# A change to a kernel

A Trainium2 kernel in raw Bass. Each change is traced through the code before it is run; then its result is given, and at the end why.

## The inputs

From the reference program:

~~~python
kernel_name = 'mk_gnn_resnorm_d4_gnn_r32_5e09a2'
~~~

The reference program's inputs, by name, type and shape:

~~~text
x: float32 [3125, 128]
src: int32 [50000]
dst: int32 [50000]
edge_attr_128: float32 [50000, 128]
L0_gnn_u: float32 [1, 64]
L0_gnn_W1a: float32 [256, 256]
L0_gnn_b1a: float32 [256]
L0_gnn_W1b: float32 [256, 256]
L0_gnn_b1b: float32 [256]
L0_gnn_W2a: float32 [384, 256]
L0_gnn_b2a: float32 [256]
L0_gnn_W2b: float32 [256, 128]
L0_gnn_b2b: float32 [128]
L1_gnn_W1: float32 [128, 128]
L1_gnn_att_src1: float32 [4, 32]
L1_gnn_att_dst1: float32 [4, 32]
L1_gnn_b1: float32 [128]
L1_gnn_W2: float32 [128, 128]
L1_gnn_att_src2: float32 [1, 128]
L1_gnn_att_dst2: float32 [1, 128]
L1_gnn_b2: float32 [128]
L2_gnn_Ws0: float32 [128, 256]
L2_gnn_Wn0: float32 [128, 256]
L2_gnn_b0: float32 [256]
L2_gnn_Ws1: float32 [256, 256]
L2_gnn_Wn1: float32 [256, 256]
L2_gnn_b1: float32 [256]
L2_gnn_Ws2: float32 [256, 128]
L2_gnn_Wn2: float32 [256, 128]
L2_gnn_b2: float32 [128]
L3_gnn_mlp_w: float32 [128, 128]
L3_gnn_mlp_b: float32 [128]
L3_gnn_scale: float32 [128]
~~~

## The kernel

This version passes the check below. Parts that the changes do not touch are left out, as marked.

~~~python
from contextlib import ExitStack
import concourse.bass as bass
from concourse import mybir
F32 = mybir.dt.float32
BF16 = mybir.dt.bfloat16
I32 = mybir.dt.int32
ALU = mybir.AluOpType
ACT = mybir.ActivationFunctionType
AX_X = mybir.AxisListType.X
P = 128
N_NODES, N_EDGES, D = 3125, 50000, 128
NB = -(-N_EDGES // P)
NT = 26
NODES = NT * P
S = NB + NT - 1
G = 4
PAIRS = 4
UNROLL = 4
NG = S // G
CH = 98
NCH = 4
BCH = S // 4
# ... lines 23 to 30 stand in the diff
EPS = 1e-5
HEADS = 4
assert NG % (2 * PAIRS) == 0 and NG % UNROLL == 0 and UNROLL % 2 == 0 and S % (2 * G) == 0 and NCH * CH >= NB and NCOL * COLS == NODES and S <= 512 and NT * P > N_NODES + 1
assert all(n > LAG + 1 and NB + RING_FIRST[k] <= 16 * n * G for k, n in RING_GROUPS.items())
# ... lines 35 to 41 left out
    at, out = 0, {}
# ... lines 43 to 46 left out
W_AT, W_COLS = offsets({k: c * n for k, (c, n) in WEIGHTS.items()})
B_AT, B_COLS = offsets(BIAS_ROWS)
R_AT, R_COLS = offsets(SPREAD_ROWS)
# ... lines 50 to 56 stand in the diff
          ("sh1", 16, "act"), ("p2", 7, "act"), ("out2", 7, "dve"), ("last", 14, "act")]
FILLS = [(name, u, who) for name, n, who in STAGES for u in range(n)]
FIRST_FILL = {name: [f[0] for f in FILLS].index(name) for name, _, _ in STAGES}
RING = 4
TABLE_PARTS = 4
# ... lines 62 to 77 left out
RING_COUNT = ring_counts()
def program(nc, edges_i, src_blocks, ea_blocks, x_rows, xT_in, wpack, bpack, rpack, out):
    with ExitStack() as ctx:
        def sb(name, shape, dt=F32):
            return ctx.enter_context(nc.sbuf_tensor(name, shape, dt))
        def sem(name):
# ... lines 84 to 89 stand in the diff
        x_sb = sb("x_sb", [P, NT, D])
        xT = sb("xT", [P, NODES])
        h_sb = sb("h_sb", [P, NT, D + 2 * HEADS])
        y_sb = sb("y_sb", [P, NT, D])
        w_sb = sb("w_sb", [P, W_COLS])
        b_sb = sb("b_sb", [1, B_COLS])
        r_sb = sb("r_sb", [P, R_COLS])
        ident = sb("ident", [P, P])
# ... lines 98 to 101 left out
        part = sb("part", [P, 1])
        src_idx = sb("src_idx", [P, S + 2 * G], I32)
        dst_rel = sb("dst_rel", [P, S])
        last_rel = sb("last_rel", [P, S])
        tile_i = sb("tile_i", [1, S], I32)
# ... lines 107 to 112 stand in the diff
        Wc = sb("Wc", [P, 2, 256])
        bc = sb("bc", [1, 256])
        gcat = {"gat1": sb("gcat1", [P, D + 2 * HEADS]), "gat2": sb("gcat2", [P, D + 2])}
# ... lines 116 to 121 stand in the diff
        idx_stage = sb("idx_stage", [P, PAIRS, 2 * G], I32)
        rows = sb("rows", [P, 2, G, 256])
        onehot = sb("onehot", [P, 2, G, P])
        ea_sb = sb("ea_sb", [P, 2, G, P])
        s_run = sb("s_run", [P, 2, G * P])
        w_run = sb("w_run", [P, 2, G * P])
        flat = big[:, :, :].rearrange("p a n -> p (a n)")
        def part_of_big(at, n):
            return flat[:, at:at + n]
        lo = 3 * NODES
        MLP_RING = lo - RING_FIRST["mlp"] * ROW["mlp"]
# ... lines 133 to 145 left out
        edges_f = part_of_big(2048, 2048).rearrange("p (k c e) -> p k c e", k=4, c=NCH)
# ... lines 147 to 152 left out
        chunk_part = part_of_big(7150, NCH)
        key = part_of_big(7155, 1)
        last_f = part_of_big(7160, S)
        tile_col = part_of_big(7580, 4)
# ... lines 157 to 162 stand in the diff
            return part_of_big(at, NT * SUMS[k]).rearrange("p (t f) -> p t f", t=NT)
        spare = big[:, 2, :]
        node_sums = ps[:, 0:7, :].rearrange("p a n -> p (a n)")[:, 0:NODES].rearrange("p (t f) -> p t f", t=NT)
        slot_f = {"mlp": ea_sb[0:1, 0, :, :].rearrange("p g e -> p (g e)")[:, 0:S], "sage": s_run[0:1, 0, 0:S]}
# ... lines 167 to 201 left out
        sel_ready, cols_moved, rows_moved, tables_ready, rows_ready, rows_stored = (
            sem("sel_ready"), sem("cols_moved"), sem("rows_moved"), sem("tables_ready"), sem("rows_ready"),
            sem("rows_stored"))
        dve_link, act_link = sem("dve_link"), sem("act_link")
        fill_done, read_by = sem("fill_done"), {"act": sem("read_by_act"), "dve": sem("read_by_dve")}
        table_written = sem("table_written")
        acc_zeroed = sem("acc_zeroed")
# ... lines 209 to 222 left out
        totals_bounded, totals_inverted = sem("totals_bounded"), sem("totals_inverted")
# ... lines 224 to 226 left out
        ring_filled = [sem(f"ring_filled{q}") for q in range(max(RING_GROUPS.values()))]
# ... lines 228 to 232 left out
        onehot_ready, summed, accumulated = sem("onehot_ready"), sem("summed"), sem("accumulated")
        ea_loaded = [sem("ea_loaded0"), sem("ea_loaded1")]
# ... lines 235 to 239 left out
        dst_terms_ready = sem("dst_terms_ready")
        rel_ready, taken, logit_ready, logit_turned = (
            sem("rel_ready"), sem("taken"), sem("logit_ready"), sem("logit_turned"))
# ... lines 243 to 248 stand in the diff
            return isinstance(x, int) and x < n
        def slots(eng, slot, tail, head=2, tiles_of=None, ways=2):
# ... lines 251 to 266 left out
        def step_values(eng_type, ints, g, top, groups=1):
            return nc.values_load_multi_w_load_instructions(
                ints[0:1, bass.ds(g * G, groups * G)], engines=(eng_type,), min_val=0, max_val=top,
                skip_runtime_bounds_check_because="the merge path, counted on the chip, stays in the grid")[1]
        def step_ints(eng_type, ints, g, top):
# ... lines 272 to 282 stand in the diff
        def sums_before(k):
            return G * NG * sum(p in SUMMED_ON_DVE for p in PASSES[:PASSES.index(k)])
        block = ctx.enter_context(nc.Block())
        @block.sync
        def _(sp):
            sp.dma_start(edges_in[0:CH, :], edges_i).then_inc(edges_loaded, 16)
            sp.dma_start(xT[:, :], xT_in).then_inc(x_loaded, 16)
            def write_parts(to, rows_sb, per, ready):
                units = packs(per)
                for i in range(TABLE_PARTS):
                    lo, hi = (-(-len(units) * k // TABLE_PARTS) for k in (i, i + 1))
                    tiles = slice(units[lo][0], units[hi - 1][-1] + 1)
                    sp.wait_ge(*ready(hi - 1))
                    sp.dma_start(to[:, tiles, :], rows_sb[:, tiles, :]).then_inc(table_written, 16)
# ... lines 297 to 304 left out
            def load_ea(g, b, freed, at):
                if not early(g, 2):
                    sp.wait_ge(freed, at + g - 1)
                for j, blk in enumerate(step_values(mybir.EngineType.SP, block_i, g, NB - 1)):
                    sp.dma_start(ea_sb[:, b, j, :], ea_blocks[bass.ds(blk, 1), :, :].rearrange("o p e -> p (o e)"))\
                      .then_inc(ea_loaded[b], 16)
# ... lines 311 to 317 left out
            sp.wait_ge(sel_ready, 1)
            sp.wait_ge(slots_ready, 1)
            slots(sp, lambda g, b: load_ea(g, b, edge_product, 0), 0)
            def softmax_rows(k):
                n, heads = SOFTMAX[k]
                sp.wait_ge(rows_stored, 128)
                sp.wait_ge(acc_zeroed, PASSES.index(k) + 1)
                def slot(s, b):
                    if has(s, 1):
                        if not early(s, 3):
                            sp.wait_ge(rise_ready, n * NG + s - 2)
                        load_rows_of(neg_rows, neg_b, neg_loaded, s - 1, 1 - b)
                    if has(s):
                        if not heads:
                            load_ea(s, b, taken, n * NG)
                        else:
                            if not early(s, 2):
                                sp.wait_ge(rel_ready, n * NG + s - 1)
                            load_rows_of(rel_rows, rel_b, rel_loaded, s, b)
                slots(sp, slot, 1, head=4)
            write_table("gat1", h_sb[:, :, 0:ROW["gat1"]], "h1", 3)
            softmax_rows("gat1")
# ... lines 340 to 349 stand in the diff
                sp.wait_ge(x_ready, 3 * NPACK + u + 1)
                at = slice(tiles[0], min(tiles[-1] + 1, full))
                if at.start < at.stop:
                    sp.dma_start(out_tiles[:, at, :], x_sb[:, at, :]).then_inc(out_written, 16)
            sp.dma_start(out[full * P:N_NODES, :], x_sb[0:N_NODES - full * P, full, :]).then_inc(out_written, 16)
            sp.wait_ge(out_written, 16 * (1 + -(-full // 4)))
        @block.gpsimd
        def _(pool):
            pool.iota(iota_i[:, :], pattern=[[1, S]], base=0, channel_multiplier=0).then_inc(iotas_ready, 1)
            pool.iota(part_i[:, :], pattern=[[0, 1]], base=0, channel_multiplier=1).then_inc(iotas_ready, 1)
            pool.wait_ge(src_ready, 1)
            def gather_pass(k, *freed):
                to, loaded = [rows[:, 0], rows[:, 1]], gathered
                n = len(to)
                staged = loads_before(k) // (NG // 2) * (NG // 2 + 1)
                def stage(pair, to):
                    pool.tensor_copy(idx_stage[:, to, :], src_idx[:, bass.ds(pair * 2 * G, 2 * G)])\
                        .then_inc(idx_staged, 1)
                def pair(p, par, peeled):
                    for b in range(2):
                        if not (peeled and p * 2 < n):
                            for read, read_at in freed:
                                pool.wait_ge(read, read_at + p * 2 + b - (n - 1))
                        if b == 0:
                            pool.wait_ge(idx_staged, staged + p + 1)
                            pool.sem_inc(pool_tick, 1)
                        else:
                            stage(p + 1, (par + 1) % PAIRS)
                        for j in range(G):
                            pool.indirect_dma_start(
                                to[(2 * par + b) % n][:, j, 0:ROW[k]], None, table[k],
                                bass.IndirectOffsetOnAxis(idx_stage[:, par, b * G + j:b * G + j + 1], 0))\
                                .then_inc(loaded[(2 * par + b) % n], 16)
                pool.wait_ge(table_written, 16 * TABLE_PARTS * (PASSES.index(k) + 1))
                if staged:
                    pool.wait_ge(idx_staged, staged)
                stage(0, 0)
                for p in range(PAIRS):
                    pair(p, p, True)
                with pool.Fori(1, NG // (2 * PAIRS)) as i:
                    for p in range(PAIRS):
                        pair(i * PAIRS + p, p, False)
            def gather_blocks(k, freed, at, lag):
                ring, n = ring_of(k), RING_GROUPS[k]
                pool.wait_ge(table_written, 16 * TABLE_PARTS * (PASSES.index(k) + 1))
                for j in range(NBG):
                    if j >= n:
                        pool.wait_ge(freed, at + j - n + lag)
                    for block in range(j * G, min((j + 1) * G, NB)):
                        if k == "mlp" and block == n * G - RING_FIRST[k]:
                            pool.wait_ge(slots_ready, 1)
                        pool.indirect_dma_start(
                            ring[:, (block + RING_FIRST[k]) % (n * G), :], None, table[k],
                            bass.IndirectOffsetOnAxis(src_block[:, block:block + 1], 0))\
                            .then_inc(ring_filled[j % n], 16)
            pool.wait_ge(src_loaded, 16)
            gather_blocks("mlp", pre_ready, 0, LAG)
            gather_pass("gat1", (leak_ready, 0), (taken, 0))
            gather_pass("gat2", (leak_ready, NG), (taken, NG))
# ... lines 409 to 415 stand in the diff
            for c in range(NCH):
                mm = pe.matmul(ps[0:NT - 1, 0, 0:1], below[0:CH, c, 0:NT - 1], ones[0:CH, 0:1],
                               start=(c == 0), stop=(c == NCH - 1))
# ... lines 419 to 428 left out
            def row_products(name, per, width, terms, bias, wait_for=None):
                for u, tiles in enumerate(packs(per)):
                    bank = fill(name, u)
# ... lines 432 to 441 left out
            def column_products(name, terms_of):
                for c in range(NCOL):
                    at = slice(c * COLS, (c + 1) * COLS)
                    for m in range(2):
                        bank = fill(name, 2 * c + m)
# ... lines 447 to 450 left out
            def turn_rows(name, of, ready, before=0):
                for u, tiles in enumerate(packs(4)):
                    bank = fill(name, u)
# ... lines 454 to 479 left out
            for m in range(2):
                bank = fill("Wc", m)
# ... lines 482 to 485 left out
            bank = fill("Wc", 2)
# ... lines 487 to 497 left out
            def edge_products(g):
                if g >= 2:
                    pe.wait_ge(elu_ready, g - 1)
                pe.wait_ge(ea_loaded[g % 2], 16 * G * (g // 2 + 1))
# ... lines 502 to 504 left out
            def sum_hidden(g):
                pe.wait_ge(elu_ready, g + 1)
                pe.wait_ge(onehot_ready, g + 1)
                for j in range(G):
                    if g:
                        pe.wait_ge(accumulated, G * (g - 1) + j + 1)
# ... lines 511 to 521 left out
            for m in range(2):
                for u, tiles in enumerate(packs(4)):
                    bank = fill("mT", 7 * m + u)
# ... lines 525 to 527 left out
            for u, tiles in enumerate(packs(4)):
                bank = fill("flag", u)
# ... lines 530 to 544 left out
            def softmax_pass(k):
# ... lines 546 to 589 left out
                def wait_for_maxima(x):
                    pe.wait_ge(max_ready, at + x + 1)
                    pe.wait_ge(dst_terms_ready, min(at + x + 3, at + NG) if isinstance(x, int) else at + x + 3)
# ... lines 593 to 618 left out
                def finish(x, b):
                    pe.wait_ge(turned_ready, at + x + 1)
                    pe.wait_ge(onehot_ready, all_at + x + 1)
                    for j in range(G):
                        if not early(x, 1) and j % 2 == 0:
                            pe.wait_ge(accumulated, sums_before(k) + G * (x - 1) + j + 2)
                        mm = pe.matmul(ps[:, 6 + j // 2, (j % 2) * 256:(j % 2) * 256 + width], onehot[:, b, j, :],
                                       turned[:, b, j, 0:width], start=True, stop=True)
                    mm.then_inc(summed, 1)
# ... lines 628 to 651 left out
            def sum_pass(k):
# ... lines 653 to 655 left out
                for g in range(NG):
                    b = g % 2
                    tiles = step_ints(mybir.EngineType.PE, tile_i, g, NT - 1)
                    slots_of = step_ints(mybir.EngineType.PE, slot_i["sage"], g, RING_GROUPS[k] * G - 1)
                    blocks = min(g, NBG - 1)
                    pe.wait_ge(ring_filled[blocks % RING_GROUPS[k]], RING_COUNT[k, blocks])
                    pe.wait_ge(onehot_ready, all_at + g + 1)
                    def row(j, half):
                        return ring[:, bass.ds(slots_of[j], 1), half * P:(half + 1) * P].rearrange("p o f -> p (o f)")
                    for j in range(G):
                        to = node_sums[:, bass.ds(tiles[j], 1), :].rearrange("p o f -> p (o f)")
                        mm = pe.matmul(to, onehot[:, b, j, :], row(j, 0), start=False, stop=False, skip_group_check=True)
                    if k == "sage1":
                        if g:
                            pe.wait_ge(accumulated, sums_before(k) + G * g)
# ... lines 671 to 676 stand in the diff
            pe.wait_ge(sums_read, NPACK)
            turn_rows("aT", lambda t: y_sb[:, t, :], agg_scaled)
            pe.wait_ge(read_by["act"], fills_read(FIRST_FILL["sh0"], "act"))
# ... lines 680 to 686 left out
            for c in range(NCOL):
                at = slice(c * COLS, (c + 1) * COLS)
                for m in range(2):
                    bank = fill("sh1", 2 * c + m)
                    pe.matmul(bank[:, 0:COLS], weight("Ws1", 0, m * P, P), big[:, 4, at], start=True, stop=False)
                    for t in range(at.start // P, -(-at.stop // P)):
                        lo, hi = max(at.start, t * P), min(at.stop, (t + 1) * P)
# ... lines 694 to 699 left out
            pe.wait_ge(read_by["act"], fills_read(FIRST_FILL["out2"], "act"))
            sum_pass("sage2")
            pe.wait_ge(sums_read, 3 * NPACK)
# ... lines 703 to 709 stand in the diff
                for i, t in enumerate(tiles):
                    mm = pe.transpose(bank[:, i * P:(i + 1) * P], y_sb[:, t, :], ident[:, :])
                mm.then_inc(fill_done, 1)
                bank = fill("last", 2 * u + 1)
# ... lines 714 to 720 left out
        def _(act):
            links = [0]
            def link(ins):
                links[0] += 1
                ins.then_inc(act_link, 1)
                act.wait_ge(act_link, links[0])
# ... lines 727 to 736 left out
            def copy_rows(name, per, width, to, func=ACT.Copy):
                for u, tiles in enumerate(packs(per)):
                    bank = filled(name, u)[:, 0:len(tiles) * width].rearrange("p (t f) -> p t f", f=width)
                    act.activation(to[:, tiles[0]:tiles[-1] + 1, 0:width], bank, func).then_inc(read_by["act"], 1)
            def copy_turned(name, to):
                for u, tiles in enumerate(packs(4)):
                    bank = filled(name, u)
# ... lines 744 to 747 left out
            def square_distances(k, x, b, values):
                if not early(x, 2):
                    act.wait_ge(summed, base[k] + x - 1)
                for j in range(G):
                    ins = act.activation(onehot[:, b, j, :], iota[:, 0:P], ACT.Square,
                                         bias=values[:, bass.ds(x * G + j, 1)], scale=-1.0)
                ins.then_inc(squares_ready, 1)
            def mark_edges(nth, x, b):
                act.wait_ge(squares_ready, SQUARED.index(nth) * NG + x + 1)
                act.activation(onehot[:, b], onehot[:, b], ACT.Relu, bias=ones[:, 0:1], scale=-1.0)\
                   .then_inc(onehot_ready, 1)
            act.wait_ge(rows_ready, 1)
            for q in range(4):
                act.dma_start(neg_rows[q * BCH:(q + 1) * BCH, :], row_b[0:BCH, q, 0, :]).then_inc(rows_stored, 16)
                act.dma_start(rel_rows[q * BCH:(q + 1) * BCH, :], row_b[0:BCH, q, 1, :]).then_inc(rows_stored, 16)
            act.wait_ge(rows_stored, 128)
            mean = sum_rows("mlp")
            zeros = ones[:, 0:1].unsqueeze(2).to_broadcast([P, NT, SUMS["mlp"]])
            act.activation(mean, zeros, ACT.Copy, scale=0.0).then_inc(acc_zeroed, 1)
            def exponentials_of_hidden(g):
                act.wait_ge(pre_ready, g + 1)
# ... lines 769 to 772 left out
                act.activation(halves[g % 2], halves[g % 2], ACT.Exp, scale=-1.0).then_inc(parts_ready, 1)
# ... lines 774 to 788 left out
            def low_exp(u):
                act.wait_ge(hid0_parts, 2 * u + 1)
                act.activation(neg_node(u % 4), neg_node(u % 4), ACT.Exp, scale=-1.0).then_inc(hid0_parts, 1)
            for c in range(NCOL):
                for m in range(2):
                    u = 2 * c + m
                    bank = filled("hid0", u)
# ... lines 796 to 812 left out
            def softmax_pass(k):
                n, heads = SOFTMAX[k]
                at = n * NG
                extra = 2 * heads if heads else D
                def make_logits(x, b):
                    act.wait_ge(leak_ready, at + x + 1)
                    if not early(x, 2):
                        act.wait_ge(logit_turned, at + x - 1)
                    terms = leaks[:, b, 1, 0:G * heads].rearrange("p (g h) -> p g h", g=G).unsqueeze(2)\
                        .to_broadcast([P, G, D // heads, heads])
                    act.activation(logit[:, b, :].rearrange("p (g f h) -> p g f h", g=G, h=heads), terms, ACT.Copy)\
                       .then_inc(logit_ready, 1)
                def copy_turned_sums(x, b):
                    act.wait_ge(turn_done, at + x + 1)
                    if not early(x, 2):
                        act.wait_ge(summed, base[k] + x - 1)
                    act.activation(turned[:, b, :, 0:D], ps[:, 4, :].rearrange("p (g f) -> p g f", g=G), ACT.Copy)
                    at_5 = b * G * extra if heads else 0
                    act.activation(turned[:, b, :, D:D + extra],
                                   ps[:, 5, at_5:at_5 + G * extra].rearrange("p (g f) -> p g f", g=G), ACT.Copy)\
                       .then_inc(turned_ready, 1)
                def exponentials(x, b):
                    act.wait_ge(rise_ready, at + x + 1)
                    if not early(x, 2):
                        act.wait_ge(run_ready, at + x - 1)
                    act.activation(gaps[:, b, 0, :], rise[:, b, :], ACT.Relu).then_inc(gaps_split, 1)
                    act.activation(gaps[:, b, 1, :], rise[:, b, :], ACT.Relu, scale=-1.0).then_inc(gaps_split, 1)
                    act.wait_ge(gaps_split, 2 * (at + x + 1))
                    act.activation(gaps[:, b], gaps[:, b], ACT.Exp, scale=-1.0).then_inc(exp_ready, 1)
                def slot(s, b):
                    if has(s, 3):
                        square_distances(k, s - 3, 1 - b, last_rel)
                    if has(s, 4):
                        copy_turned_sums(s - 4, b)
                    if has(s, 1) and heads:
                        make_logits(s - 1, 1 - b)
                    if has(s, 3):
                        mark_edges(k, s - 3, 1 - b)
                    if has(s, 2):
                        exponentials(s - 2, b)
                slots(act, slot, 4, head=6)
                if heads:
                    act.wait_ge(gaps_in, n + 1)
                    m = NT * heads
                    act.activation(small[:, 3:5, 0:m], small[:, 3:5, 0:m], ACT.Exp).then_inc(gaps_out, 1)
            softmax_pass("gat1")
            for step in range(NPACK + 1):
# ... lines 860 to 863 left out
                if step:
                    at = pack_columns(step - 1)
                    act.wait_ge(negative_ready, step)
                    act.activation(spare[:, at], spare[:, at], ACT.Exp, scale=-1.0).then_inc(g_low, 1)
# ... lines 868 to 872 left out
            def relu_columns(name, bias, to):
                for c in range(NCOL):
                    for m in range(2):
                        bank = filled(name, 2 * c + m)
# ... lines 877 to 885 left out
            copy_rows("p1", 2, 256, low)
            mark_pass("sage1")
            relu_columns("sh1", "sb1", 0)
# ... lines 889 to 895 stand in the diff
                act.activation(y_flat[:, at], filled("last", 2 * u + 1)[:, 0:len(tiles) * D], ACT.Relu)\
                   .then_inc(read_by["act"], 1)
            norm(4)
        @block.vector
        def _(dve):
            links = [0]
            def link(ins):
                links[0] += 1
                ins.then_inc(dve_link, 1)
                dve.wait_ge(dve_link, links[0])
# ... lines 906 to 915 left out
            for c in range(NCH):
                dve.tensor_scalar(chunk_part[:, c:c + 1], part[:, :], float(c * CH), None, ALU.add)
                ins = dve.tensor_scalar(below[0:CH, c, :], ends[0:CH, :], edges_f[0:CH, 1, c, P - 1:P], None, ALU.is_gt)
            ins.then_inc(below_ready, 1)
# ... lines 920 to 928 left out
            for c in range(NCH):
                ins = dve.tensor_scalar(sel[0:CH, c, :], block_f[0:CH, :], chunk_part[0:CH, c:c + 1], None, ALU.is_equal)
            ins.then_inc(sel_ready, 1)
            link(dve.memset(src_idx[:, :], 0))
            def find_slots(k):
# ... lines 934 to 940 left out
                dve.tensor_copy(slot_i[k][:, :], slot_f[k]).then_inc(slots_ready, 1)
# ... lines 942 to 952 left out
            dve.tensor_copy(src_idx[:, 0:S], ps[:, 2, 0:S]).then_inc(src_ready, 1)
# ... lines 954 to 960 left out
            for q in range(4):
                dve.wait_ge(rows_moved, q + 1)
                bank = ps[0:BCH, 5 + q % 2, :]
                link(dve.tensor_scalar(tile_col[0:BCH, q:q + 1], bank[:, 2 * P:2 * P + 1], float(P), None, ALU.mult))
                link(dve.tensor_copy(row_f[0:BCH, q, 0, :], bank[:, P:2 * P]))
                link(dve.tensor_tensor(row_f[0:BCH, q, 0, :], bank[:, 0:P], row_f[0:BCH, q, 0, :], ALU.not_equal))
                dve.tensor_scalar(row_b[0:BCH, q, 0, :], row_f[0:BCH, q, 0, :], NEG, None, ALU.mult)
                ins = dve.tensor_scalar(row_b[0:BCH, q, 1, :], bank[:, 0:P], tile_col[0:BCH, q:q + 1], None,
                                        ALU.subtract)
# ... lines 970 to 975 stand in the diff
                                  weight("att1", 0, i, 1), None, ALU.mult).then_inc(terms_built, 1)
            dve.wait_ge(terms_built, 2)
            dve.sem_inc(att_built, 1)
# ... lines 979 to 981 left out
            dve.tensor_copy(gcat["gat1"][:, D:D + 2 * HEADS], filled("att", 0)[:, 0:2 * HEADS])\
               .then_inc(read_by["dve"], 1)
            dve.tensor_copy(gcat["gat2"][:, D:D + 2], filled("att", 1)[:, 0:2]).then_inc(read_by["dve"], 1)
            dve.tensor_copy(gcat["gat1"][:, 0:D], weight("gW1", 0))
            link(dve.tensor_copy(gcat["gat2"][:, 0:D], weight("gW2", 0)))
            def zero(k, what):
                dve.memset(what, 0.0).then_inc(acc_zeroed, 1)
                dve.wait_ge(acc_zeroed, PASSES.index(k) + 1)
            def adding(k, g, tiles, bank_of, acc):
                def add(j):
                    to = acc(tiles[j])
                    done = sums_before(k) + G * g + j
                    if not (isinstance(done, int) and done == 0):
                        dve.wait_ge(accumulated, done)
                    dve.tensor_tensor(to, to, bank_of(j), ALU.add).then_inc(accumulated, 1)
                return add
            def accumulate(k, g, tiles, bank_of, acc):
                add = adding(k, g, tiles, bank_of, acc)
                for j in range(G):
                    add(j)
# ... lines 1002 to 1005 left out
            def add_node_terms(g):
                slots_of = step_ints(mybir.EngineType.DVE, slot_i["mlp"], g, RING_GROUPS["mlp"] * G - 1)
                blocks = min(g, NBG - 1)
                dve.wait_ge(edge_product, g + 1)
                dve.wait_ge(ring_filled[blocks % RING_GROUPS["mlp"]], RING_COUNT["mlp", blocks])
                for j in range(G):
                    ins = dve.tensor_tensor(pre(g % 2)[:, j:j + 1, :], pre(g % 2)[:, j:j + 1, :],
                                            ring_of("mlp")[:, bass.ds(slots_of[j], 1), :], ALU.add)
                ins.then_inc(pre_ready, 1)
            def join_hidden(g):
                dve.wait_ge(parts_ready, 2 * (g + 1))
                if g >= 2:
                    dve.wait_ge(summed, g - 1)
                dve.scalar_tensor_tensor(elus[:, g % 2, :, 0:256], pre(g % 2), 0.0, halves[g % 2], ALU.max, ALU.add)\
                   .then_inc(elu_ready, 1)
            def add_sums(g):
# ... lines 1022 to 1024 left out
                dve.wait_ge(summed, g + 1)
                accumulate("mlp", g, tiles, lambda j: ps[:, 4 + j, 0:SUMS["mlp"]].unsqueeze(1),
                           lambda t: mean[:, bass.ds(t, 1), :])
# ... lines 1028 to 1035 left out
            dve.wait_ge(accumulated, G * NG)
            link(dve.tensor_scalar(inv_row[:, :].unsqueeze(2), mean[:, :, 2 * P:2 * P + 1], 1.0, None, ALU.max))
            link(dve.reciprocal(inv_row[:, :], inv_row[:, :]))
            link(dve.tensor_tensor(mean, mean, inv_row[:, :].unsqueeze(2).to_broadcast([P, NT, SUMS["mlp"]]),
                                   ALU.mult))
# ... lines 1041 to 1110 left out
            def softmax_pass(k):
                n, heads = SOFTMAX[k]
                at, all_at, width = n * NG, base[k], SUMS[k]
                acc = sum_rows(k)
# ... lines 1115 to 1215 left out
                dve.wait_ge(accumulated, sums_before(k) + G * NG)
                return acc
            def attention_output(k, acc, bias):
# ... lines 1219 to 1256 left out
                def add_bias(u):
                    dve.wait_ge(loops_added, first + u + 1)
                    row = spread(bias).unsqueeze(1).to_broadcast([P, len(packs(4)[u]), D])
# ... lines 1260 to 1282 left out
            def sum_pass(k):
                if k == "sage1":
                    for g in range(NG):
                        add_wide(g)
                    dve.wait_ge(accumulated, sums_before(k) + G * NG)
                dve.wait_ge(summed, base[k] + NG)
            def add_wide(g):
                tiles = step_values(mybir.EngineType.DVE, tile_i, g, NT - 1)
                dve.wait_ge(summed, base["sage1"] + g + 1)
                accumulate("sage1", g, tiles, lambda j: ps[:, 7, j * P:(j + 1) * P].unsqueeze(1),
                           lambda t: y_sb[:, bass.ds(t, 1), :])
# ... lines 1294 to 1300 stand in the diff
            dve.wait_ge(agg_scaled, NPACK)
            dve.sem_inc(sums_read, NPACK)
            dve.wait_ge(read_by["act"], fills_read(FIRST_FILL["sh0"], "act"))
            zero("sage1", y_sb[:, :, :])
            sum_pass("sage1")
            for u in range(NPACK):
                link(scaled_sums(u, h_sb))
                dve.tensor_tensor(y_sb[:, of_pack(u), :], y_sb[:, of_pack(u), :], per_node(inv_row[:, of_pack(u)]),
                                  ALU.mult).then_inc(agg_scaled, 1)
            dve.wait_ge(agg_scaled, 2 * NPACK)
# ... lines 1311 to 1316 stand in the diff
            dve.wait_ge(sums_scaled, NPACK)
            dve.sem_inc(sums_read, NPACK)
            def join_sage(u):
                dve.tensor_tensor(y_sb[:, of_pack(u), :], bank_rows("out2", u), y_sb[:, of_pack(u), :], ALU.add)\
                   .then_inc(read_by["dve"], 1)
            def add_residual(u):
                dve.wait_ge(read_by["dve"], fills_read(FIRST_FILL["out2"] + u + 1, "dve"))
# ... lines 1324 to 1334 stand in the diff
            def divide(u):
                dve.wait_ge(totals_inverted, u + 1)
                dve.tensor_tensor(y_sb[:, of_pack(u), :], acc[:, of_pack(u), 0:D], totals(u), ALU.mult)\
                   .then_inc(agg3_ready, 1)
            def scale_output(u):
                dve.wait_ge(read_by["act"], fills_read(FIRST_FILL["last"] + 2 * u + 2, "act"))
                row = spread("scale").unsqueeze(1).to_broadcast([P, len(packs(4)[u]), D])
                dve.tensor_tensor(y_sb[:, of_pack(u), :], y_sb[:, of_pack(u), :], row, ALU.mult).then_inc(y_half, 1)
            def add_both_residuals(u):
                dve.wait_ge(y_half, u + 1)
                dve.scalar_tensor_tensor(y_sb[:, of_pack(u), :], x_sb[:, of_pack(u), :], 2.0, y_sb[:, of_pack(u), :],
                                         ALU.mult, ALU.add).then_inc(y_made, 1)
            dve.wait_ge(table_written, 16 * 7 * TABLE_PARTS)
            norm(4, bound_totals, invert_totals, divide, pause, scale_output, add_both_residuals)
def lay_out(inputs):
# ... lines 1350 to 1363 left out
    ea_blocks = np.ascontiguousarray(ea.reshape(NB, P, D).transpose(0, 2, 1))
# ... lines 1365 to 1407 left out
~~~

## The check

Each version is built for the chip and then run in the instruction-level simulator with its race detector on. The run must end, and the outputs must be finite and agree with the reference within bounds. A version can fail by a data race, a semaphore race, a deadlock, NaN or inf, wrong values, a read of memory that it has not written, or a refusal by the build. The simulator fills memory that was never written with NaN and refuses most reads of bytes that still belong to an earlier tile. The race detector takes semaphore waits and drains, with what follows from them, as order. Queue order serves between TensorE's matmuls and transposes, except in the row-tile case below; on another engine it does not order a compute instruction's write after an earlier compute instruction's read, whatever the distance. It also counts as data races, when nothing orders them, two engines on one PSUM bank and 32-partition quadrant, reads included; two matmuls from different row tiles of one tiling mode into one bank and quadrant; and two Pool instructions in which different Q7 cores both read or both write the same 16 partitions, the cores being counted from each operand's start partition. A wait on an engine's compute instruction covers its earlier compute instructions. Most reads of SBUF or PSUM bytes last written under another tensor's name are refused, padding included.

## Change 1, to the kernel above

~~~diff
--- before.py
+++ after.py
@@ -23,8 +23,8 @@
 COLS = 416
 NCOL = NODES // COLS
 PAD_NODE = NODES - 1
-RING_GROUPS = {"mlp": 12, "sage0": 13, "sage1": 13, "sage2": 13}
-RING_FIRST = {"mlp": 9, "sage0": 0, "sage1": 0, "sage2": 0}
+RING_GROUPS = {"mlp": 12, "sage0": 13, "sage1": 13, "sage2": 13, "pool": 13}
+RING_FIRST = {"mlp": 9, "sage0": 0, "sage1": 0, "sage2": 0, "pool": 0}
 NBG = -(-NB // G)
 LAG = -(-(G - 1 + NT) // G)
 NEG = -1.0e30
@@ -50,7 +50,7 @@
 PASSES = ["mlp", "gat1", "gat2", "sage0", "sage1", "sage2", "pool"]
 ROW = {"mlp": 256, "gat1": D + HEADS, "gat2": D + 1, "sage0": 128, "sage1": 256, "sage2": 128, "pool": 128}
 SUMS = {"mlp": 2 * P + 1, "gat1": D + 2 * HEADS, "gat2": D + 2, "sage0": P, "sage1": 2 * P, "sage2": P, "pool": 2 * D}
-SOFTMAX = {"gat1": (0, HEADS), "gat2": (1, 1), "pool": (2, 0)}
+SOFTMAX = {"gat1": (0, HEADS), "gat2": (1, 1)}
 STAGES = [("tab0", 13, "dve"), ("Wc", 3, "dve"), ("att", 2, "dve"), ("mT", 14, "act"), ("flag", 7, "act"),
           ("hid0", 16, "act"), ("out0", 7, "dve"), ("x1T", 7, "act"), ("h1", 9, "act"),
           ("gT", 7, "act"), ("h2", 9, "act"), ("x2T", 7, "act"), ("aT", 7, "act"), ("sh0", 16, "act"), ("p1", 13, "act"),
@@ -84,6 +84,8 @@
             return ctx.enter_context(nc.semaphore(name))
         table = {k: nc.dram_tensor(f"table_{k}", (NODES, ROW[k]), F32, kind="Internal").ap() for k in PASSES}
         neg_rows = nc.dram_tensor("neg_rows", (S, P), BF16, kind="Internal").ap()
+        prefix_blocks = nc.dram_tensor("prefix_blocks", (NB, P, P), F32, kind="Internal").ap()
+        below_blocks = nc.dram_tensor("below_blocks", (NB, P, P), F32, kind="Internal").ap()
         rel_rows = nc.dram_tensor("rel_rows", (S, P), BF16, kind="Internal").ap()
         ps = ctx.enter_context(nc.psum_tensor("ps", [P, 8, 512], F32))
         big = sb("big", [P, 6, NODES])
@@ -107,6 +109,8 @@
         block_i = sb("block_i", [1, S], I32)
         slot_i = {"mlp": sb("slot_mlp", [1, S], I32), "sage": sb("slot_sage", [1, S], I32)}
         neg_one = sb("neg_one", [P, 1])
+        ident_b = sb("ident_b", [P, P], BF16)
+        border_rows = sb("border_rows", [P, 2, NCH, P], BF16)
         src_block = sb("src_block", [P, NB], I32)
         zeros = sb("zeros", [1, 512])
         adst = sb("adst", [P, NT, 3 * HEADS], BF16)
@@ -116,6 +120,7 @@
         att_block = sb("att_block", [P, 2 * HEADS])
         head_mask = sb("head_mask", [P, HEADS])
         small = sb("small", [P, 8, NT * HEADS])
+        carry = small[:, 7, 0:2]
         stat = sb("stat", [P, 3, NT])
         inv_row = sb("inv_row", [P, NT])
         leaks = sb("leaks", [P, 2, 3, G * HEADS])
@@ -157,6 +162,11 @@
         row_f = part_of_big(7600, 4 * 2 * P).rearrange("p (q k e) -> p q k e", q=4, k=2)
         moved_last = part_of_big(9160, S)
         row_b = part_of_big(8640, 4 * 2 * P // 2).bitcast(BF16).rearrange("p (q k e) -> p q k e", q=4, k=2)
+        weighted = part_of_big(lo + RING_GROUPS["pool"] * G * P, 2 * G * 2 * D).rearrange("p (b g f) -> p b g f", b=2, g=G)
+        border_f = part_of_big(7600, NCH * P)
+        ea_groups = [ea_sb[:, b, :, :] for b in range(2)]
+        s_groups = [s_run[:, b, :].rearrange("p (g e) -> p g e", g=G) for b in range(2)]
+        w_groups = [w_run[:, b, :].rearrange("p (g e) -> p g e", g=G) for b in range(2)]
         sum_T = big[:, 0:3, :]
         def sum_rows(k):
             at = lo if k == "sage2" else 0
@@ -243,6 +253,13 @@
         max_ready, rise_ready, gaps_split, exp_ready, run_ready = (
             sem("max_ready"), sem("rise_ready"), sem("gaps_split"), sem("exp_ready"), sem("run_ready"))
         turn_done, turned_ready = sem("turn_done"), sem("turned_ready")
+        borders_made, borders_spread = sem("borders_made"), sem("borders_spread")
+        sweep_loaded = [sem("sweep_loaded0"), sem("sweep_loaded1")]
+        sweep_stored = [sem("sweep_stored0"), sem("sweep_stored1")]
+        prefix_done, maxima_done, below_done = sem("prefix_done"), sem("maxima_done"), sem("below_done")
+        below_loaded = [sem("below_loaded0"), sem("below_loaded1")]
+        edge_terms_ready, values_ready, weights_ready, weighted_ready = (
+            sem("edge_terms_ready"), sem("values_ready"), sem("weights_ready"), sem("weighted_ready"))
         def has(g, back=0):
             return not isinstance(g, int) or 0 <= g - back < NG
         def early(x, n):
@@ -272,11 +289,17 @@
             return nc.values_load_multi_w_load_instructions(
                 ints[0:1, g * G:(g + 1) * G], engines=(eng_type,), min_val=0, max_val=top,
                 skip_runtime_bounds_check_because="the merge path, counted on the chip, stays in the grid")[1]
+        def blocks_of(blocks, j):
+            return blocks[j * G:min((j + 1) * G, NB), :, :].rearrange("b f e -> f b e")
+        def size_of(j):
+            return min(G, NB - j * G)
+        def bank_groups(bank):
+            return ps[:, bank, :].rearrange("p (g f) -> p g f", g=G)
         def pre(b):
             return ps[:, 2 * b:2 * b + 2, :].rearrange("p a n -> p (a n)").rearrange("p (g f) -> p g f", g=G)
         base = {k: NG * n for n, k in enumerate(PASSES)}
         def ring_of(k):
-            at = {"mlp": MLP_RING, "sage0": 0, "sage1": 0, "sage2": 2 * NODES}[k]
+            at = {"mlp": MLP_RING, "sage0": 0, "sage1": 0, "sage2": 2 * NODES, "pool": lo}[k]
             return part_of_big(at, RING_GROUPS[k] * G * ROW[k]).rearrange("p (r f) -> p r f", f=ROW[k])
         def loads_before(k):
             return sum(NG // 2 for p in PASSES[:PASSES.index(k)] if p not in RING_GROUPS)
@@ -340,10 +363,47 @@
             write_table("gat2", h_sb[:, :, 0:ROW["gat2"]], "h2", 3)
             softmax_rows("gat2")
             write_table("sage0", x_sb[:, :, :], norms=2)
+            for j in range(NBG + 1):
+                if j < NBG:
+                    if j >= 2:
+                        sp.wait_ge(prefix_done, j)
+                    sp.dma_start(ea_groups[j % 2][:, 0:size_of(j), :], blocks_of(ea_blocks, j))\
+                      .then_inc(sweep_loaded[j % 2], 16)
+                if j:
+                    sp.wait_ge(prefix_done, j + 1)
+                    sp.dma_start(blocks_of(prefix_blocks, j - 1), s_groups[(j - 1) % 2][:, 0:size_of(j - 1), :])\
+                      .then_inc(sweep_stored[(j - 1) % 2], 16)
             write_table("sage1", low, "p1", 2)
             write_table("sage2", h_sb[:, :, 0:D], "p2", 4)
+            for b in range(2):
+                sp.wait_ge(sweep_stored[b], 16 * (NBG // 2))
+            for i in range(NBG + 1):
+                j = NBG - 1 - i
+                if i < NBG:
+                    if i >= 2:
+                        sp.wait_ge(below_done, i - 1)
+                    sp.dma_start(s_groups[i % 2][:, 0:size_of(j), :], blocks_of(prefix_blocks, j))\
+                      .then_inc(sweep_loaded[i % 2], 16)
+                    sp.dma_start(ea_groups[i % 2][:, 0:size_of(j), :], blocks_of(ea_blocks, j))\
+                      .then_inc(sweep_loaded[i % 2], 16)
+                if i:
+                    sp.wait_ge(below_done, i)
+                    sp.dma_start(blocks_of(below_blocks, j + 1), w_groups[(i - 1) % 2][:, 0:size_of(j + 1), :])\
+                      .then_inc(sweep_stored[(i - 1) % 2], 16)
             write_table("pool", x_sb[:, :, :], norms=3)
-            softmax_rows("pool")
+            for b in range(2):
+                sp.wait_ge(sweep_stored[b], 16 * NBG)
+            sp.wait_ge(below_done, NBG)
+            for g in range(NG):
+                b = g % 2
+                blocks = step_ints(mybir.EngineType.SP, block_i, g, NB - 1)
+                if g >= 2:
+                    sp.wait_ge(edge_terms_ready, g - 1)
+                for j in range(G):
+                    sp.dma_start(ea_sb[:, b, j, :], ea_blocks[bass.ds(blocks[j], 1), :, :].rearrange("o p e -> p (o e)"))\
+                      .then_inc(ea_loaded[b], 16)
+                    sp.dma_start(s_groups[b][:, j, :], below_blocks[bass.ds(blocks[j], 1), :, :].rearrange("o p e -> p (o e)"))\
+                      .then_inc(below_loaded[b], 16)
             full = N_NODES // P
             out_tiles = out[0:full * P, :].rearrange("(t p) f -> p t f", p=P)
             for u, tiles in enumerate(packs(4)):
@@ -409,7 +469,7 @@
             gather_blocks("sage0", summed, base["sage0"], LAG)
             gather_blocks("sage1", summed, base["sage1"], LAG)
             gather_blocks("sage2", summed, base["sage2"], LAG)
-            gather_pass("pool", (taken, 2 * NG))
+            gather_blocks("pool", weighted_ready, 0, LAG)
         @block.tensor
         def _(pe):
             pe.wait_ge(below_ready, 1)
@@ -671,6 +731,19 @@
                         for j in range(G):
                             mm = pe.matmul(ps[:, 7, j * P:(j + 1) * P], onehot[:, b, j, :], row(j, 1), start=True, stop=True)
                     mm.then_inc(summed, 1)
+                    if k == "sage0" and g < NBG:
+                        spread_borders(0, g, g, prefix_done, g + 1 if g else 0)
+                    if k == "sage2" and g < NBG:
+                        spread_borders(1, NBG - 1 - g, NBG + g, below_done, g)
+            def spread_borders(kind, j, nth, read, times):
+                if times:
+                    pe.wait_ge(read, times)
+                for i in range(size_of(j)):
+                    c, row = divmod(j * G + i, CH)
+                    mm = pe.matmul(bank_groups(7)[:, i, :], ident_b[0:CH, row:row + 1].to_broadcast([CH, P]),
+                                   border_rows[0:CH, kind, c, :], start=True, stop=True)
+                mm.then_inc(borders_spread, 1)
+            pe.wait_ge(borders_made, 2)
             pe.wait_ge(slots_ready, 2)
             pe.wait_ge(read_by["act"], fills_read(FIRST_FILL["aT"], "act"))
             sum_pass("sage0")
@@ -703,7 +776,37 @@
             row_products("out2", 4, D, [(big[:, 0, :], weight("Ws2", 0)), (big[:, 1, :], weight("Ws2", 1))],
                          bias_row("sb2"))
             pe.wait_ge(read_by["dve"], fills_read(FIRST_FILL["last"], "dve"))
-            softmax_pass("pool")
+            def edge_terms(g):
+                b, blocks = g % 2, min(g, NBG - 1)
+                slots_of = step_ints(mybir.EngineType.PE, slot_i["sage"], g, RING_GROUPS["pool"] * G - 1)
+                if g >= 2:
+                    pe.wait_ge(weighted_ready, g - 1)
+                    pe.wait_ge(weights_ready, g - 1)
+                pe.wait_ge(ea_loaded[b], 16 * G * (NG // 2 + g // 2 + 1))
+                pe.wait_ge(below_loaded[b], 16 * G * (g // 2 + 1))
+                for j in range(G):
+                    pe.matmul(bank_groups(b)[:, j, :], ea_sb[:, b, j, :], ident[:, :], start=True, stop=True)
+                pe.wait_ge(ring_filled[blocks % RING_GROUPS["pool"]], RING_COUNT["pool", blocks])
+                for j in range(G):
+                    row = ring_of("pool")[:, bass.ds(slots_of[j], 1), :].rearrange("p o f -> p (o f)")
+                    pe.matmul(bank_groups(2 + b)[:, j, :], s_groups[b][:, j, :], ident[:, :], start=True, stop=False)
+                    mm = pe.matmul(bank_groups(2 + b)[:, j, :], ident[:, :], row, start=False, stop=True)
+                mm.then_inc(edge_terms_ready, 1)
+            def sum_weighted(g):
+                b = g % 2
+                pe.wait_ge(weighted_ready, g + 1)
+                pe.wait_ge(onehot_ready, base["pool"] + g + 1)
+                if g >= 2:
+                    pe.wait_ge(accumulated, sums_before("pool") + G * (g - 1))
+                for j in range(G):
+                    mm = pe.matmul(ps[:, 4 + 2 * b + j // 2, (j % 2) * 256:(j % 2) * 256 + 256], onehot[:, b, j, :],
+                                   weighted[:, b, j, :], start=True, stop=True)
+                mm.then_inc(summed, 1)
+            for g in range(NG + 2):
+                if g < NG:
+                    edge_terms(g)
+                if g >= 2:
+                    sum_weighted(g - 2)
             for u, tiles in enumerate(packs(4)):
                 bank = fill("last", 2 * u)
                 pe.wait_ge(agg3_ready, u + 1)
@@ -889,7 +992,14 @@
             copy_rows("p2", 4, D, h_sb)
             mark_pass("sage2")
             norm(3)
-            softmax_pass("pool")
+            for g in range(NG):
+                b = g % 2
+                square_distances("pool", g, b, dst_rel)
+                mark_edges("pool", g, b)
+                act.wait_ge(edge_terms_ready, g + 1)
+                if g >= 2:
+                    act.wait_ge(summed, base["pool"] + g - 1)
+                act.activation(weighted[:, b, :, D:2 * D], bank_groups(2 + b), ACT.Exp).then_inc(weights_ready, 1)
             for u, tiles in enumerate(packs(4)):
                 at = pack_columns(u)
                 act.activation(xT[:, at], filled("last", 2 * u)[:, 0:len(tiles) * P], ACT.Copy).then_inc(read_by["act"], 1)
@@ -970,6 +1080,12 @@
                 ins.then_inc(rows_ready_parts, 1)
             dve.wait_ge(rows_ready_parts, 4)
             dve.drain().then_inc(rows_ready, 1)
+            dve.tensor_copy(ident_b[:, :], ident[:, :])
+            border = border_f.rearrange("p (c e) -> p c e", c=NCH)
+            for kind, other in enumerate((2, 3)):
+                link(dve.tensor_tensor(border[0:CH], edges_f[0:CH, 1], edges_f[0:CH, other], ALU.not_equal))
+                dve.tensor_scalar(border_rows[0:CH, kind], border[0:CH], NEG, None, ALU.mult).then_inc(borders_made, 1)
+                dve.wait_ge(borders_made, kind + 1)
             link(dve.tensor_reduce(head_mask[:, :], ident[:, :].rearrange("p (c h) -> p h c", h=HEADS), AX_X, ALU.add))
             for i in range(2):
                 dve.tensor_scalar(att_block[:, i * HEADS:(i + 1) * HEADS], head_mask[:, :],
@@ -1294,7 +1410,38 @@
             def scaled_sums(u, to):
                 return dve.tensor_tensor(to[:, of_pack(u), 0:D], node_sums[:, of_pack(u), :],
                                          per_node(inv_row[:, of_pack(u)]), ALU.mult)
+            def find_prefixes():
+                dve.memset(s_run[:, 1, G * P - 1:G * P], 0.0).then_inc(prefix_done, 1)
+                dve.wait_ge(prefix_done, 1)
+                for j in range(NBG):
+                    b, n = j % 2, size_of(j) * P
+                    dve.wait_ge(borders_spread, j + 1)
+                    dve.wait_ge(sweep_loaded[b], 16 * (j // 2 + 1))
+                    if j >= 2:
+                        dve.wait_ge(sweep_stored[b], 16 * (j // 2))
+                    if j:
+                        dve.wait_ge(prefix_done, j + 1)
+                    dve.tensor_tensor_scan(s_run[:, b, 0:n], ps[:, 7, 0:n], ea_sb[:, b, :, :].rearrange("p g e -> p (g e)")[:, 0:n],
+                                           s_run[:, 1 - b, G * P - 1:G * P], ALU.add, ALU.max).then_inc(prefix_done, 1)
+            def subtract_maxima():
+                dve.memset(carry[:, :], 0.0).then_inc(maxima_done, 1)
+                dve.wait_ge(maxima_done, 1)
+                for i in range(NBG):
+                    b, n = i % 2, size_of(NBG - 1 - i) * P
+                    dve.wait_ge(borders_spread, NBG + i + 1)
+                    dve.wait_ge(sweep_loaded[b], 16 * (NBG // 2) + 32 * (i // 2 + 1))
+                    if i >= 2:
+                        dve.wait_ge(sweep_stored[b], 16 * (NBG // 2) + 16 * (i // 2))
+                    maxima = ps[:, 7, 0:n]
+                    dve.tensor_tensor_scan(maxima[:, ::-1], maxima[:, ::-1], s_run[:, b, 0:n][:, ::-1],
+                                           carry[:, b:b + 1], ALU.add, ALU.max).then_inc(maxima_done, 1)
+                    dve.wait_ge(maxima_done, 2 * i + 2)
+                    dve.tensor_copy(carry[:, 1 - b:2 - b], ps[:, 7, 0:1]).then_inc(maxima_done, 1)
+                    dve.wait_ge(maxima_done, 2 * i + 3)
+                    dve.tensor_tensor(w_run[:, b, 0:n], ea_sb[:, b, :, :].rearrange("p g e -> p (g e)")[:, 0:n],
+                                      maxima, ALU.subtract).then_inc(below_done, 1)
             dve.sem_inc(acc_zeroed, 1)
+            find_prefixes()
             sum_pass("sage0")
             for u in range(NPACK):
                 scaled_sums(u, y_sb).then_inc(agg_scaled, 1)
@@ -1311,6 +1458,7 @@
             dve.sem_inc(sums_read, NPACK)
             dve.sem_inc(acc_zeroed, 1)
             dve.wait_ge(read_by["act"], fills_read(FIRST_FILL["out2"], "act"))
+            subtract_maxima()
             sum_pass("sage2")
             for u in range(NPACK):
                 scaled_sums(u, y_sb).then_inc(sums_scaled, 1)
@@ -1324,11 +1472,41 @@
                 dve.scalar_tensor_tensor(y_sb[:, of_pack(u), :], y_sb[:, of_pack(u), :], 0.0, x_sb[:, of_pack(u), :],
                                          ALU.max, ALU.add).then_inc(y_made, 1)
             norm(3, join_sage, add_residual)
-            acc = softmax_pass("pool")
+            acc = sum_rows("pool")
+            zero("pool", acc)
+            def join_values(g):
+                b, blocks = g % 2, min(g, NBG - 1)
+                slots_of = step_ints(mybir.EngineType.DVE, slot_i["sage"], g, RING_GROUPS["pool"] * G - 1)
+                dve.wait_ge(edge_terms_ready, g + 1)
+                for j in range(G):
+                    ins = dve.tensor_tensor(bank_groups(b)[:, j:j + 1, :], bank_groups(b)[:, j:j + 1, :],
+                                            ring_of("pool")[:, bass.ds(slots_of[j], 1), :], ALU.add)
+                    ins.then_inc(values_ready, 1)
+            def weigh_values(g):
+                b = g % 2
+                dve.wait_ge(values_ready, G * (g + 1))
+                dve.wait_ge(weights_ready, g + 1)
+                dve.tensor_tensor(weighted[:, b, :, 0:D], weighted[:, b, :, D:2 * D], bank_groups(b), ALU.mult)\
+                   .then_inc(weighted_ready, 1)
+            def add_weighted(g):
+                b = g % 2
+                tiles = step_ints(mybir.EngineType.DVE, tile_i, g, NT - 1)
+                dve.wait_ge(summed, base["pool"] + g + 1)
+                accumulate("pool", g, tiles,
+                           lambda j: ps[:, 4 + 2 * b + j // 2, (j % 2) * 256:(j % 2) * 256 + 256].unsqueeze(1),
+                           lambda t: acc[:, bass.ds(t, 1), :])
+            for g in range(NG + 3):
+                if g < NG:
+                    join_values(g)
+                if 3 <= g:
+                    add_weighted(g - 3)
+                if g < NG:
+                    weigh_values(g)
+            dve.wait_ge(accumulated, sums_before("pool") + G * NG)
             def totals(u):
                 return acc[:, of_pack(u), D:2 * D]
             def bound_totals(u):
-                dve.tensor_scalar(totals(u), totals(u), 1.0, None, ALU.max).then_inc(totals_bounded, 1)
+                dve.tensor_scalar(totals(u), totals(u), 1e-30, None, ALU.max).then_inc(totals_bounded, 1)
             def invert_totals(u):
                 dve.wait_ge(totals_bounded, u + 1)
                 dve.reciprocal(totals(u), totals(u)).then_inc(totals_inverted, 1)
~~~

### Trace

1. The hunks in order, with NB = 391, S = 416, NG = 104, NBG = 98, NODES = 3328, lo = 9984, LAG = 8.
- `RING_GROUPS`/`RING_FIRST` gain "pool" (13 groups, first 0); `SOFTMAX` loses it.
- New DRAM `prefix_blocks` and `below_blocks`; SBUF `ident_b` (256 B) and `border_rows` (2048 B); `carry` is a view of `small`.
- Views of `big`: `weighted`, `border_f` at 7600; group views of `ea_sb`, `s_run`, `w_run`.
- New semaphores and helpers; `ring_of("pool")` at lo.
- SP: forward sweep, backward sweep, pool loads. Pool: `gather_blocks("pool", weighted_ready, 0, LAG)`.
- PE: `spread_borders` into bank 7; `edge_terms` into banks 0-3; `sum_weighted` into banks 4-7.
- ACT: one-hot and `Exp` loop for "pool".
- DVE: `ident_b` and `border_rows` built after the `rows_ready` drain; `find_prefixes`, `subtract_maxima`, `join_values`, `weigh_values`, `add_weighted`; bound 1e-30.

2. Layout of the pool pass. The ring takes 13*4*128 = 6656 floats, 9984..16640. `weighted` takes 2*4*256 = 2048, 16640..18688, below 19968. The accumulator at 0 takes 26*256 = 6656. These three are disjoint.

3. Does the pool ring overwrite a live group? Group j replaces group j-13, whose last block is 4(j-13)+3; it is last used at step 4j-49+25 = 4j-24, group j-6. The wait is `weighted_ready >= j-13+8 = j-5`, so groups 0..j-6 are done. `weigh_values` waits `values_ready` (four per group, since the increment sits inside the loop) and `weights_ready`, which follows `edge_terms_ready`, so both ring readers are covered.

4. PSUM in the pool pass. `edge_terms(g)` for g = 2 waits `weighted_ready` 1 and `weights_ready` 1, so group 0's readers of banks 0 and 2 have ended. In bank 2+b each `start=True` is followed at once by its own accumulating matmul, so the next j's clearing of bits cuts no open sum. `sum_weighted(2)` waits `accumulated` at sums_before+4, which is group 0 added. Order holds here.

5. Forward sweep counts. The memset gives `prefix_done` 1; scan j gives j+2. SP loads j = 2 after `prefix_done >= 2` (scan 0 done), and stores j-1 after j+1, which is scan j-1. PE rewrites bank 7 for g = 1 after `prefix_done >= 2`. The last trip, j = 97, has size min(4, 391-388) = 3, and the store uses the same size. The loads to each parity number 49, so both sides agree on 16*49.

6. Backward sweep. For i = 0 the wait is 784+32, two loads; for i = 97, 784+32*49. `below_done` n means n groups finished, and the carry copy from bank 7 is waited before the subtraction that increments it. SP begins after `sweep_stored` 784 on both parities, so the reads of `prefix_blocks` follow its writes. The pool loads wait `sweep_stored` 16*98, so `below_blocks` is complete as well. `ea_loaded` continues from 52 groups per parity, which the mlp pass left, matching `NG // 2`.

7. Border setup on DVE. Added right after `dve.drain().then_inc(rows_ready, 1)`:
`dve.tensor_tensor(border[0:CH], edges_f[0:CH, 1], edges_f[0:CH, other], ALU.not_equal)` for other = 2 and 3. Writes go to `big` 7600..8112, where `row_f` lay. Its earlier DVE readers are ended by `dve.wait_ge(rows_ready_parts, 4)` and the drain, so that reuse is ordered. The mlp ring's low slots (from 7680) are filled only after `slots_ready`, and the place of that increment is in left-out lines, so no finding rests on it.

8. The reads of `edges_f`. It is `part_of_big(2048, 2048)` split by k into 512 each: k = 1 at 2560..3072, k = 2 at 3072..3584, k = 3 at 3584..4096, partitions 0..97. Question: who writes these bytes next? `sum_rows("mlp")` starts at 0 and spans 26*257 = 6682 floats, 0..6682, on all 128 partitions. It contains all of `edges_f`.

9. That writer is ACT: `act.activation(mean, zeros, ACT.Copy, scale=0.0).then_inc(acc_zeroed, 1)`. Its printed predecessors run without a gap: `act.wait_ge(rows_ready, 1)`, eight DMAs of `row_b`, `act.wait_ge(rows_stored, 128)`. Before the change every printed DVE use of `edges_f` stood ahead of the `rows_ready` drain, so the drain protected them.

10. Can something still order the new reads before that write? `rows_ready` comes from the drain, which precedes the border instructions in DVE's stream; a wait on it covers earlier instructions only. `rows_stored` counts ACT's own DMAs, triggered by `rows_ready`. The border work signals `borders_made`, and its only printed cross-engine waiter is PE's `pe.wait_ge(borders_made, 2)`, much later. In the other direction DVE's printed waits there are `link` and `borders_made`, both its own. The Trainium skill's architecture overview says that engines run in parallel and synchronise only through semaphores. Nothing therefore orders DVE's two reads against ACT's write of the same bytes.

11. Timing does not close it. The DMAs' fixed cost probably makes the zeroing land after the border reads, but that is only a likelihood, and the race detector counts only waits and drains. Were the zeroing first, the borders would all become 0 and the maxima would run over every edge.

12. Remaining places. `spread_borders` contracts 98 rows in bf16 with a one-column selector; block 390 gives c = 3, row = 96, in range. The scans take one PSUM and one SBUF tensor input, which the PSUM rules allow. The new SBUF is about 2.3 KiB. No earlier refusal shows in printed lines; how values combined in the removed pass lies in left-out lines.

13. Weighing. The one certain fault is the unordered pair from steps 8-10: DVE reading `edges_f` after the drain while ACT, released by that drain, zeroes `mean` over it. It occurs in the setup phase, before any sweep. Both accesses lie on every schedule, so the forecast is a data race reported on SBUF tensor `big`.

Verdict before the run: it fails with a data race (chance of passing: 4 in 100).

### Result

The version failed with a data race.

~~~text
RaceCondition: Single-core race (core 0)
WRITE(big) without proper synchronization with prior op READ(big) which is DVE instruction #70, but this WRITE is only synchronized with DVE instructions through #66.
Prior Instruction I-56522 : DVE TensorTensor wait:S[borders_made]>=1 out=[dt.float32@big_set+7600:[[19968, 98], [1, 512]]] in=[dt.float32@big_set+2560:[[19968, 98], [1, 512]], dt.float32@big_set+3584:[[19968, 98], [1, 512]]] op=AluOpType.not_equal  update:S[dve_link]++1
Current Instruction I-50733 : ACT Activation wait:S[rows_stored]>=128 out=[dt.float32@big_set:[[19968, 128], [1, 6682]]] in=[dt.float32@ones_set:[[128, 128], [0, 26], [0, 257]], 0, 0, 0] func=ActivationFunctionType.Copy  update:S[acc_zeroed]++1
~~~

## Trying a fix

Steps 8 to 10 found it. Instruction #70 is the second border `not_equal`, reading `big` at 2560 and 3584; ACT's `mean` zeroing writes 0..6682, synchronised only through #66. The border reads must precede the drain that raises `rows_ready`.

~~~diff
--- before.py
+++ after.py
@@ -1080,5 +1080,4 @@
                 ins.then_inc(rows_ready_parts, 1)
             dve.wait_ge(rows_ready_parts, 4)
-            dve.drain().then_inc(rows_ready, 1)
             dve.tensor_copy(ident_b[:, :], ident[:, :])
             border = border_f.rearrange("p (c e) -> p c e", c=NCH)
@@ -1087,4 +1086,5 @@
                 dve.tensor_scalar(border_rows[0:CH, kind], border[0:CH], NEG, None, ALU.mult).then_inc(borders_made, 1)
                 dve.wait_ge(borders_made, kind + 1)
+            dve.drain().then_inc(rows_ready, 1)
             link(dve.tensor_reduce(head_mask[:, :], ident[:, :].rearrange("p (c h) -> p h c", h=HEADS), AX_X, ALU.add))
             for i in range(2):
~~~

ACT's wait on `rows_ready` now covers both border reads. `rows_ready_parts` still orders reuse of `row_f`'s area, no awaited count changes, and the waits now ahead of the drain (`link` and `borders_made`) are met by DVE's own earlier instructions, so no deadlock arises from the move. The remaining risk is a fault in the sweeps or the pool pass that the early race hid, or border values whose construction rests on left-out lines; the printed counts balance. Chance of passing: 77 in 100.

The patched version passed the check.

The pass confirms that raising `rows_ready` behind the border work orders both reads before ACT's zeroing; the patched version was not run on a chip. The patch cures the fault and keeps all of the change. It gives up an overlap: ACT's eight `row_b` DMAs now also wait for the border work. A wait on `borders_made` just before the zeroing would order the same accesses and keep that overlap. No hunk was tested alone.

## Why change 1 failed

Of DVE's own instructions, a wait on a drain's increment covers only those issued before the drain. Before the change the printed `edges_f` uses stood there, so `rows_ready` covered them; the rule comes from the check's account of waits and drains as order.

The hazard reaches a chip too: the architecture overview of the Trainium skill calls unsynchronised access to the same memory a real hazard. A late read would see zeros and lose borders. The DMAs may hide this by delay (not run).

The trace in hindsight. Steps 8 to 10 decided it, and they hold: they placed the reads inside the zeroed range and found that `rows_ready` covers nothing issued after the drain.

Recounted and found to hold: 26*257 = 6682, the ring bound j-6, 16*49 = 784, and block 390 at c = 3, row 96.

Step 7 left the place of the `slots_ready` increment open, in left-out lines. The patched version passes with the ring and the border area at the same offsets, though the border work now stands before the drain, so the check finds no fault there. Step 11's timing was a guess; no run on a chip measures it. The forecast named one fault, and the pass shows no second one behind it.

To carry over. When instructions are added behind a drain or increment that releases another engine, check whether that engine then overwrites what they read or write, or reads what they write, with no other order between the two: the old signal covers only what preceded it. Views that share one large buffer need their offsets compared in numbers.
